# A change to a kernel

A Trainium2 kernel in raw Bass. Each change is traced through the code before it is run; then its result is given, and at the end why.

## The inputs

From the reference program:

~~~python
kernel_name = 'mk_gnn_preln_d1_gnn_r64_d209f4'
_drawn_inputs = setup_inputs
def setup_inputs(seed: int=0):
    np.random.seed(seed)
    _w = jnp.asarray
    def _rec_inputs():
        import jax
        import jax.numpy as jnp
        _gk = jax.random.key(seed)
        x = -0.0001126 + 1 * jax.random.normal(jax.random.fold_in(_gk, 1), (50000, 256), jnp.float32)
        src = jax.random.randint(jax.random.fold_in(_gk, 2), (12500,), 0, 50000, jnp.int32)
        dst = jax.random.randint(jax.random.fold_in(_gk, 3), (12500,), 0, 50000, jnp.int32)
        _o = jnp.argsort(dst, stable=True)
        src = src[_o]
        dst = dst[_o]
        edge_type_8 = jax.random.randint(jax.random.fold_in(_gk, 12), (12500,), 0, 8, jnp.int32)
        return (x, src, dst, edge_type_8)
    x, src, dst, edge_type_8 = _rec_inputs()
    def _L0_gnn_setup():
        import jax, jax.numpy as jnp
        import numpy as np
        N = 30000
        E = 9375
        FIN = 256
        FOUT = 256
        R = 8
        key = jax.random.key(seed)
        ks = jax.random.split(key, 6)
        x = jax.random.normal(ks[0], (N, FIN), dtype=jnp.float32)
        W = jax.random.normal(ks[1], (R, FIN, FOUT), dtype=jnp.float32) * (1.0 / np.sqrt(FIN))
        W_root = jax.random.normal(ks[2], (FIN, FOUT), dtype=jnp.float32) * (1.0 / np.sqrt(FIN))
        bias = jax.random.normal(ks[3], (FOUT,), dtype=jnp.float32) * 0.01
        edge_index = jax.random.randint(ks[4], (2, E), 0, N, dtype=jnp.int64)
        edge_type = jax.random.randint(ks[5], (E,), 0, R, dtype=jnp.int64)
        return {'x': x, 'W': W, 'W_root': W_root, 'bias': bias, 'edge_index': edge_index, 'edge_type': edge_type}
    _L0_gnn_all = _L0_gnn_setup()
    _L0_gnn_in = {k: v for k, v in _L0_gnn_all.items() if k in ('W', 'W_root', 'bias')}
    del _L0_gnn_all
    return {'x': x, 'src': src, 'dst': dst, 'edge_type_8': edge_type_8, 'L0_gnn_W': _L0_gnn_in['W'], 'L0_gnn_W_root': _L0_gnn_in['W_root'], 'L0_gnn_bias': _L0_gnn_in['bias']}
def setup_inputs(seed=0):
    import zlib
    import numpy as np
    out = dict(_drawn_inputs(seed))
    spreads = {}
    factors = {'L0_gnn_bias': 8.0}
    for name, (base, spread) in spreads.items():
        noise = np.random.default_rng([zlib.crc32(name.encode()), seed]).standard_normal(out[name].shape)
        drawn = base * np.exp(spread * noise) if base else spread * noise
        out[name] = jnp.asarray(drawn.astype(out[name].dtype))
    for name, factor in factors.items():
        out[name] = (out[name] * factor).astype(out[name].dtype)
    return out
~~~

## The kernel

This version passes the check below. Parts that the changes do not touch are left out, as marked.

~~~python
from contextlib import ExitStack
import concourse.bass as bass
from concourse import mybir
F32 = mybir.dt.float32
F32R = mybir.dt.float32r
BF16 = mybir.dt.bfloat16
I32 = mybir.dt.int32
ALU = mybir.AluOpType
ACT = mybir.ActivationFunctionType
AX_X = mybir.AxisListType.X
P = 128
DENSE, PAIRS = 4, 2
XRING = 9
MSLOTS, MTILES = 5, 6
ASLOTS, ATILES = 7, 4
PSLOTS = 4
# ... lines 17 to 19 left out
SORT_BLOCKS = 10
AHEAD0, AHEAD = 5, 2
BATCH = 5
RING = 2 * SORT_BLOCKS
PRE, SORT, LINK, MSG, BRIDGE, AGG, ROOT = range(7)
# ... lines 25 to 30 stand in the diff
def cdiv(a, b):
    return -(-a // b)
def wait(eng, sem, value):
# ... lines 34 to 40 stand in the diff
        self.agg = not dense and step.kind == AGG
        self.tile = None if dense else step.nth * step.edge_tiles + 2 * pair
class Step:
    def __init__(self, plan, s):
        self.s = s
        self.kind = max(k for k in range(7) if plan.first[k] <= s)
        self.nth = s - plan.first[self.kind]
        self.xslot, self.x_landed = s % XRING, 16 * (s // XRING + 1)
        self.edge_tiles = {MSG: MTILES, AGG: ATILES}.get(self.kind, 0)
        self.tiles = DENSE + self.edge_tiles
        ring = {MSG: MSLOTS, AGG: ASLOTS}.get(self.kind, 1)
        self.slot, self.turn = self.nth % ring, self.nth // ring
        self.gx = MTILES * self.slot
        self.gm = AGG_M[self.slot % ASLOTS]
class Plan:
    def __init__(self, n, f, e, r):
        self.N, self.F, self.E, self.R = n, f, e, r
        self.GROUP = P * DENSE
        self.STEPS = cdiv(n, self.GROUP)
        self.BLOCK = P - 1
        self.FULL = cdiv(e, self.BLOCK)
        self.BLOCKS = cdiv(self.FULL, ATILES) * ATILES
        self.TILES = cdiv((e + r * (P - 1)) // P, MTILES) * MTILES
        assert self.BLOCKS % SORT_BLOCKS == 0
        lengths = [PRE_STEPS, self.BLOCKS // SORT_BLOCKS, LINK_STEPS, self.TILES // MTILES, BRIDGE_STEPS,
                   self.BLOCKS // ATILES]
        lengths.append(self.STEPS - sum(lengths))
# ... lines 68 to 83 stand in the diff
        return self.steps[s] if 0 <= s < self.STEPS else None
    def job(self, n):
        return self.jobs[n] if 0 <= n < len(self.jobs) else None
def build(nc, x, src, dst, etype, W, W_root, bias, out):
    N, F = x.shape
    R = W.shape[0]
    E = src.shape[0]
    KC = F // P
    pl = Plan(N, F, E, R)
    BLOCK, BLOCKS, TILES, STEPS = pl.BLOCK, pl.BLOCKS, pl.TILES, pl.STEPS
    SORT0, LINK0, MSG0, BRIDGE0, AGG0, ROOT0 = (pl.first[k] for k in (SORT, LINK, MSG, BRIDGE, AGG, ROOT))
    COLS = TILES + BLOCKS
    MSTEPS, ASTEPS = BRIDGE0 - MSG0, ROOT0 - AGG0
# ... lines 97 to 104 stand in the diff
        def sb(name, shape, dt=F32):
            return ctx.enter_context(nc.sbuf_tensor(name, shape, dt))
        early = ExitStack()
        def pre(name, shape, dt=F32):
            return early.enter_context(nc.sbuf_tensor(name, shape, dt))
        def ps(name, shape, dt=F32):
            return ctx.enter_context(nc.psum_tensor(name, shape, dt))
        def sem(name):
            return ctx.enter_context(nc.semaphore(name))
        msgs = nc.dram_tensor("msgs", [TILES * P, F], F32, kind="Internal").ap()
        dsts = nc.dram_tensor("dsts", [BLOCKS, P], F32, kind="Internal").ap()
        wr_sb = sb("wr_sb", [P, KC, F])
        wr_a = sb("wr_a", [P, KC, F], F32R)
        wr_b = sb("wr_b", [P, KC, F], F32R)
        ident = sb("ident", [P, P])
# ... lines 120 to 125 stand in the diff
        wcol = sb("wcol", [P, BLOCKS])
        gidx = sb("gidx", [P, COLS], I32)
        midx = sb("midx", [P, BLOCKS], I32)
        oidx = sb("oidx", [P, BLOCKS], I32)
        packs_i = sb("packs_i", [1, MSTEPS], I32)
        need_i = sb("need_i", [1, 2, BLOCKS], I32)
        xr = [sb(f"xr{u}", [P, DENSE, F]) for u in range(XRING)]
        gs = sb("gs", [P, GTILES, F])
        smat = [sb(f"smat{u}", [P, ATILES, P]) for u in range(2)]
        raw = [sb(f"raw{u}", [P, DENSE + MTILES, 3]) for u in range(2)]
        std = [sb(f"std{u}", [P, DENSE + MTILES]) for u in range(2)]
        rstd = [sb(f"rstd{u}", [P, DENSE + MTILES]) for u in range(4)]
        nmean = [sb(f"nmean{u}", [P, DENSE + MTILES]) for u in range(4)]
        h = [sb(f"h{v}", [P, 2, F]) for v in range(2)]
        whole = ExitStack()
        hT = [whole.enter_context(nc.sbuf_tensor(f"hT{v}", [P, 2 * KC, P], F32)) for v in range(2)]
# ... lines 142 to 151 stand in the diff
        iota_f = pre("iota_f", [P, P])
        line_i = pre("line_i", [P, 1], I32)
        line_f = pre("line_f", [P, 1])
        types_i = pre("types_i", [P, R], I32)
        types = pre("types", [P, R])
        bias3 = pre("bias3", [P, F])
        bres = pre("bres", [P, F])
        rowd_i = pre("rowd_i", [BLOCKS, P + 1], I32)
# ... lines 160 to 179 left out
        coll = pre("coll", [P, BLOCKS])
# ... lines 181 to 183 left out
        tile_type = pre("tile_type", [1, TILES])
        packs = pre("packs", [1, 2, TILES // 2])
        need = pre("need", [1, 2, BLOCKS])
        link_col = pre("link_col", [BLOCKS, 4, R])
# ... lines 188 to 195 stand in the diff
        psT = [ps(f"psT{v}", [P, 2 * KC, P]) for v in range(2)]
        psO = [ps(f"psO{v}", [P, 2, F]) for v in range(PSLOTS)]
        psR = ps("psR", [P, 512])
        psP = ps("psP", [P, 512])
        s_fill = sem("s_fill")
        s_pool = sem("s_pool")
        s_eps = sem("s_eps")
# ... lines 203 to 208 stand in the diff
        s_warm = sem("s_warm")
        rows_made = sem("rows_made")
        s_c = sem("s_c")
        s_pp = sem("s_pp")
        s_pv = sem("s_pv")
        s_cols = sem("s_cols")
        s_lane = sem("s_lane")
        s_tile = sem("s_tile")
        s_perm = sem("s_perm")
        s_gidx = sem("s_gidx")
        s_turned = sem("s_turned")
# ... lines 220 to 227 stand in the diff
        g_in = [sem(f"g_in{u}") for u in range(MSLOTS)]
        a_in = [sem(f"a_in{t}") for t in range(ASTEPS)]
        m_in = [sem(f"m_in{u}") for u in range(ASLOTS)]
        m_out = [sem(f"m_out{u}") for u in range(MSLOTS)]
# ... lines 232 to 240 left out
        hb_ready = sem("hb_ready")
        wa_ready = sem("wa_ready")
        wb_ready = sem("wb_ready")
        prods = sem("prods")
        joins = sem("joins")
        fin_d = sem("fin_d")
        fin_e = sem("fin_e")
# ... lines 248 to 256 left out
            r0 = min(st.s * pl.GROUP, LASTROW)
            return t[r0:r0 + pl.GROUP, :].rearrange("(p j) f -> p (j f)", p=P)
        def flat(t):
# ... lines 260 to 265 stand in the diff
            if st.kind == MSG:
                return gs[:, st.gx + 2 * q:st.gx + 2 * q + 2, :]
            b = st.nth * ATILES + 2 * q
            return orow[:, b:b + 2, :]
        @block.sync
        def _(sp):
            LAST = pl.FULL - 1
            TAIL = E - (BLOCK * LAST - 1)
            def load_list(row, lst, width, signal):
                body = bass.AP(tensor=lst.tensor, offset=BLOCK - 1, ap=[[BLOCK, LAST - 1], [1, width]])
                sp.dma_start(row[1:LAST, 0:width], body).then_inc(signal, 16)
                sp.dma_start(row[0:1, 1:width], lst[0:width - 1].rearrange("(a c) -> a c", a=1)).then_inc(signal, 16)
                sp.dma_start(row[LAST:LAST + 1, 0:TAIL],
                             lst[E - TAIL:E].rearrange("(a c) -> a c", a=1)).then_inc(signal, 16)
            def load_x(s):
                sp.dma_start(flat(xr[s % XRING]), node_rows(x, pl.step(s))).then_inc(x_in[s % XRING], 16)
            sp.wait_ge(s_fill, 1)
            b1 = bias.rearrange("(a c) -> a c", a=1)
            for j in range(3):
                sp.dma_start(bias3[32 * j:32 * j + 1, :], b1).then_inc(s_bias, 16)
            sp.wait_ge(s_fill, 4)
            load_list(rowt_i, etype, P, s_ltype)
            load_x(1)
# ... lines 289 to 300 stand in the diff
            def relay(st):
                sp.wait_ge(x_out[st.xslot], st.x_landed)
                sp.sem_inc(rows_out, 1)
                if st.s + XRING < STEPS:
                    load_x(st.s + XRING)
            for st in pl.steps:
                sp.wait_ge(fin_d, PAIRS * (st.s + 1))
                if st.s == STEPS - 1:
                    relay(pl.step(st.s - 1))
                sp.dma_start(node_rows(out, st), flat(xr[st.xslot])).then_inc(x_out[st.xslot], 16)
                if st.kind == MSG:
                    sp.wait_ge(fin_e, last_edge(st))
                    sp.dma_start(msgs[st.nth * MTILES * P:(st.nth + 1) * MTILES * P, :].rearrange("(k p) f -> p k f", k=MTILES),
                                 gs[:, st.gx:st.gx + MTILES, :]).then_inc(m_out[st.slot], 16)
                if st.s == MSG0 + 1:
                    sp.wait_ge(s_dst, 1)
                    sp.dma_start(dsts[:, :], rowe[:, :]).then_inc(s_dsts, 16)
                if st.s == BRIDGE0:
                    sp.wait_ge(s_dsts, 16)
                    for t in range(2):
                        spread_dst(pl.step(AGG0 + t))
                if st.kind == AGG and st.s + 2 < ROOT0:
                    sp.wait_ge(fin_e, last_edge(st))
                    spread_dst(pl.step(st.s + 2))
                if 0 < st.s < STEPS - 1:
                    relay(pl.step(st.s - 1))
            relay(pl.step(STEPS - 1))
        @block.gpsimd
        def _(pool):
            G = nc.gpsimd
            G.memset(bias3[:, :], 0.0).then_inc(s_fill, 1)
            G.memset(rowt_i[:, :], R).then_inc(s_fill, 1)
            G.memset(rows_i[:, :], 0).then_inc(s_fill, 1)
            G.memset(rowd_i[:, :], PAD).then_inc(s_fill, 1)
            G.memset(eps[:, :], EPS).then_inc(s_eps, 1)
            G.memset(ident[:, :], 0.0).then_inc(s_pool, 1)
            G.memset(ones_all[:, :], 1.0).then_inc(s_pool, 1)
            G.memset(ones_agg[:, :], 1.0).then_inc(s_pool, 1)
            G.iota(iota_i[:, :], [[1, P]], base=0, channel_multiplier=0).then_inc(s_pool, 1)
            G.iota(types_i[:, :], [[1, R]], base=0, channel_multiplier=0).then_inc(s_pool, 1)
            G.memset(upper[:, :], 0.0).then_inc(s_pool, 1)
            G.memset(ones[:, :], 1.0).then_inc(s_pool, 1)
            G.memset(notfirst[:, :], 1.0).then_inc(s_pool, 1)
            G.iota(line_i[:, :], [[0, 1]], base=0, channel_multiplier=1).then_inc(s_line, 1)
            pool.wait_ge(s_pool, 8)
            G.affine_select(out=ident[:, :], in_=ident[:, :], compare_op=ALU.not_equal, fill=1.0,
                            base=0, pattern=[[-1, P]], channel_multiplier=1).then_inc(s_pool, 1)
            G.memset(ones_agg[:, 0:1], 0.0).then_inc(s_pool, 1)
# ... lines 349 to 363 stand in the diff
                    G.indirect_dma_start(
                        out=gs[:, st.gx + k, :], out_offset=None, in_=x[:, :],
                        in_offset=bass.IndirectOffsetOnAxis(ap=gidx[:, c:c + 1], axis=0)).then_inc(g_in[st.slot], 16)
            def gather_block(b):
                G.indirect_dma_start(
                    out=orow[:, b, :], out_offset=None, in_=x[:, :],
                    in_offset=bass.IndirectOffsetOnAxis(ap=gidx[:, TILES + b:TILES + b + 1], axis=0)
                ).then_inc(a_in[b // ATILES], 16)
            def gather_m(st):
                for k in range(ATILES):
                    c = st.nth * ATILES + k
                    G.indirect_dma_start(
                        out=gs[:, st.gm + k, :], out_offset=None, in_=msgs[:, :],
                        in_offset=bass.IndirectOffsetOnAxis(ap=midx[:, c:c + 1], axis=0)).then_inc(m_in[st.slot], 16)
            pool.wait_ge(s_gidx, 1)
            for s in range(MSG0, BRIDGE0):
                st = pl.step(s)
                wait(pool, m_out[st.slot], 16 * st.turn)
# ... lines 382 to 388 stand in the diff
                        gather_block(b)
            fetched = min(AHEAD * (MSTEPS - AHEAD0), free_after_sort)
            pool.wait_ge(fin_e, last_edge(pl.step(BRIDGE0 - 1)))
# ... lines 392 to 397 left out
            for u in range(MSLOTS):
                pool.wait_ge(m_out[u], 16 * sum(1 for i in range(MSTEPS) if i % MSLOTS == u))
            pool.sem_inc(fetches, 1)
            for t in range(ASLOTS):
                gather_m(pl.step(AGG0 + t))
            for s in range(AGG0, ROOT0):
                if s >= AGG0 + 1 and s - 1 + ASLOTS < ROOT0:
                    pool.wait_ge(fin_e, last_edge(pl.step(s - 1)))
                    pool.sem_inc(fetches, 1)
                    gather_m(pl.step(s - 1 + ASLOTS))
# ... lines 408 to 410 left out
            for b in range(pl.FULL):
                if b % ATILES == 0:
                    pool.wait_ge(fin_e, last_edge(pl.step(AGG0 + b // ATILES)))
                steps_needed = G.value_load(need_i[0:1, 1, b:b + 1], min_val=1, max_val=STEPS)
                pool.wait_ge(rows_out, steps_needed)
                pool.sem_inc(fetches, 1)
                G.indirect_dma_start(
                    out=out[:, :], out_offset=bass.IndirectOffsetOnAxis(ap=oidx[:, b:b + 1], axis=0),
# ... lines 419 to 421 left out
        def _(act):
            A = nc.scalar
            A.dma_start(flat(xr[0]), node_rows(x, pl.step(0))).then_inc(x_in[0], 16)
            A.dma_start(wr_sb[:, :, :], W_root.rearrange("(k p) f -> p k f", p=P)).then_inc(s_wr, 16)
            act.wait_ge(s_eps, 1)
            A.activation(warm[:, :], eps[:, :], ACT.Sqrt).then_inc(s_warm, 1)
            def deviations(st):
                n, u = st.tiles, st.s % 2
                act.wait_ge(stats, st.s + 1)
                A.activation(std[u][:, 0:n], raw[u][:, 0:n, 2], ACT.Sqrt, scale=1.0 / F,
                             bias=eps[:, 0:1]).then_inc(std_ready, 1)
            def norm(j):
                st, u = j.step, j.step.s % 4
                if j is st.jobs[0]:
                    act.wait_ge(ln_ready, st.s + 1)
                wait(act, turned, j.n - 1)
                for c in range(2):
                    t = 2 * j.pair + c
                    rows1 = xr[st.xslot][:, t, :] if j.dense else edge_x(st, j.pair)[:, c, :]
                    t += 0 if j.dense else DENSE
                    ins = A.activation(h[j.n % 2][:, c, :], rows1, ACT.Relu,
                                       scale=rstd[u][:, t:t + 1], bias=nmean[u][:, t:t + 1])
                ins.then_inc(normed, 1)
            def evacuate(j):
                act.wait_ge(turned, j.n + 1)
                wait(act, prods, j.n - 1)
                into = hT_a if j.split else hT
                A.activation(into[j.n % 2][:, :, :], psT[j.n % 2][:, :, :], ACT.Copy).then_inc(hT_ready, 1)
            def carry_on(j, c):
                b = j.tile + c + 1
                if b == BLOCKS:
                    return
                to = pl.step(AGG0 + b // ATILES)
                if b % ATILES == 0:
# ... lines 456 to 470 stand in the diff
            deviations(pl.step(1))
            act.wait_ge(s_wr, 16)
            A.activation(wr_a[:, :, :], wr_sb[:, :, :], ACT.Copy).then_inc(wa_ready, 1)
            for st in pl.steps:
                after_edges = st.s > 0 and pl.step(st.s - 1).kind in EDGES
                nxt, far = pl.step(st.s + 1), pl.step(st.s + 2)
                if after_edges and st.kind not in EDGES:
                    deviations(nxt)
                for i, j in enumerate(st.jobs):
                    for back_by in (2, 1):
                        old = pl.job(j.n - 1 - back_by)
# ... lines 482 to 492 stand in the diff
                    deviations(far)
        @block.vector
        def _(dve):
            V = nc.vector
            chain, pe_done = [0], [0]
            def link(ins):
                chain[0] += 1
                ins.then_inc(s_c, 1)
# ... lines 501 to 504 left out
            def to_pe(ins):
                ins.then_inc(s_pv, 1)
            def bn(st, pairs):
                for q in pairs:
                    if q == 0:
                        dve.wait_ge(x_in[st.xslot], st.x_landed)
                    if q == PAIRS:
                        if st.kind == MSG:
                            dve.wait_ge(g_in[st.slot], 16 * MTILES * (st.turn + 1))
                        else:
                            dve.wait_ge(a_in[st.nth], 16 * ATILES)
                    rows2 = xr[st.xslot][:, 2 * q:2 * q + 2, :] if q < PAIRS else edge_x(st, q - PAIRS)
                    ins = V.bn_stats(raw[st.s % 2][:, 2 * q:2 * q + 2, :].rearrange("p t c -> p (t c)"),
                                     rows2.rearrange("p t f -> p f t"))
                    if q == st.tiles // 2 - 1:
                        ins.then_inc(stats, 1)
            def scales(st):
# ... lines 522 to 525 left out
                ins = V.scalar_tensor_tensor(out=nmean[u][:, 0:n], in0=raw[st.s % 2][:, 0:n, 1], scalar=-1.0,
                                             in1=rstd[u][:, 0:n], op0=ALU.mult, op1=ALU.mult)
                if st.kind == AGG:
                    ins.then_inc(nm_ready, 1)
                    dve.wait_ge(nm_ready, st.nth + 1)
                    V.memset(rstd[u][0:1, DENSE:n], 0.0)
                    ins = V.memset(nmean[u][0:1, DENSE:n], 0.0)
                ins.then_inc(ln_ready, 1)
            def all_pairs(st):
                return range(st.tiles // 2)
            def bias_parts():
                dve.wait_ge(s_bias, 48)
                link(V.tensor_copy(bias_rows[:, :], bias3[:, :]))
                link(V.tensor_tensor(bres[:, :], bias3[:, :], bias_rows[:, :], ALU.subtract))
                V.tensor_copy(bias_rows[32:64, :], bres[32:64, :])
                link(V.tensor_copy(bias_rows[64:P, :], bres[64:P, :]))
                link(V.tensor_tensor(bres[64:P, :], bres[64:P, :], bias_rows[64:P, :], ALU.subtract))
                V.tensor_copy(bias_rows[64:P, :], bres[64:P, :]).then_inc(rows_made, 1)
            def take_types():
# ... lines 545 to 547 left out
                tb = rowt[:, :].rearrange("b (a j) -> b a j", a=1).broadcast_to([BLOCKS, R, P])
                yb = types[0:BLOCKS, :].rearrange("b (r a) -> b r a", a=1).broadcast_to([BLOCKS, R, P])
                link(V.tensor_tensor(by_type(onehot), tb, yb, ALU.is_equal))
# ... lines 551 to 553 left out
            def type_starts():
# ... lines 555 to 560 left out
                link(V.tensor_tensor(total[:, 4, :], total[:, 3, :], total[:, 2, :], ALU.subtract))
# ... lines 562 to 564 left out
            def places():
                ob = total[0:BLOCKS, 5, :].rearrange("b (r a) -> b r a", a=1).broadcast_to([BLOCKS, R, P])
# ... lines 567 to 581 left out
            def take_columns():
                from_pe()
                V.tensor_copy(coll[:, :], psP[:, 0:BLOCKS]).then_inc(s_cols, 1)
                link(V.tensor_copy(colq[:, :], psP[:, BLOCKS:2 * BLOCKS]))
                link(V.tensor_copy(cols_[:, :], psP[:, 2 * BLOCKS:3 * BLOCKS]))
            first_tasks = (take_types, rank_types, type_starts, places, own_places, take_sources, split_places, take_columns)
# ... lines 588 to 593 stand in the diff
            def take_sorted():
                dve.wait_ge(s_perm, BLOCKS)
                V.tensor_copy(gidx[:, 0:TILES], psR[:, 0:TILES]).then_inc(s_gidx, 1)
            def types_of_tiles():
# ... lines 598 to 601 left out
            def pack_types():
                from_pe()
                link(V.tensor_copy(tile_type[:, :], psP[0:1, 0:TILES]))
# ... lines 605 to 608 left out
                part = packs[:, 1, 0:MSTEPS]
                link(V.scalar_tensor_tensor(out=part, in0=three[:, 2, :], scalar=float(R * R), in1=three[:, 1, :],
                                            op0=ALU.mult, op1=ALU.add))
                link(V.scalar_tensor_tensor(out=part, in0=part, scalar=float(R * R), in1=three[:, 0, :],
                                            op0=ALU.mult, op1=ALU.add))
                V.tensor_copy(packs_i[:, :], part).then_inc(s_types, 1)
            def take_destinations():
                dve.wait_ge(s_ldst, 48)
                link(V.tensor_copy(rowd[:, :], rowd_i[:, :]))
# ... lines 618 to 620 left out
            def destination_rows():
                link(V.tensor_tensor(rowx[:, :], rowd[:, 0:P], rowd[:, 1:P + 1], ALU.is_equal))
# ... lines 623 to 626 left out
            def destination_columns():
                from_pe()
                V.tensor_copy(gidx[:, TILES:COLS], psP[:, 0:BLOCKS]).then_inc(s_turned, 1)
# ... lines 630 to 632 left out
            def same_rows():
                sb8 = rowx[:, 0:P - 1].rearrange("b (a j) -> b a j", a=1).broadcast_to([BLOCKS, R, P - 1])
# ... lines 635 to 642 left out
            def run_ends():
                link(V.tensor_copy(link_col[:, 0, :], by_type(rank)[:, :, P - 1]))
                link(V.tensor_copy(link_col[:, 1, :], by_type(back)[:, :, 1]))
                link(V.tensor_copy(link_col[:, 2, :], rowx[:, 0:1].broadcast_to([BLOCKS, R])))
# ... lines 647 to 692 left out
            msg_tasks = {0: take_destinations, 1: destination_rows, 2: destination_columns, 3: same_rows,
                         4: forward_runs, 5: backward_runs, 6: run_ends, 7: join_blocks, 8: forward_joined,
                         9: backward_joined, 10: own_counts, 11: weights, 12: take_weights, 13: steps_needed}
            def select(st):
                dve.wait_ge(d_in[st.nth % 2], 16 * (st.nth // 2 + 1))
                for k in range(ATILES):
                    b = st.nth * ATILES + k
                    ins = V.tensor_scalar(smat[st.nth % 2][:, k, :], smat[st.nth % 2][:, k, :], cold[:, b:b + 1],
                                          wcol[:, b:b + 1], ALU.is_equal, ALU.mult)
                ins.then_inc(s_ready, 1)
            def split(j):
                if j and j.split:
                    dve.wait_ge(hT_ready, j.n + 1)
                    wait(dve, prods, j.n - 1)
                    V.tensor_tensor(hT_b[j.n % 2][:, :, :], psT[j.n % 2][:, :, :], hT_a[j.n % 2][:, :, :].bitcast(F32),
                                    ALU.subtract).then_inc(hb_ready, 1)
            def finish(j):
                st, v = j.step, j.n % PSLOTS
                if j.dense:
                    dve.wait_ge(prods, j.n + 1)
# ... lines 713 to 718 stand in the diff
                    else:
                        dve.wait_ge(joins, BLOCKS)
# ... lines 721 to 726 stand in the diff
            bn(pl.step(0), range(PAIRS))
            bias_parts()
            scales(pl.step(0))
            dve.wait_ge(s_pool, 12)
            bn(pl.step(1), range(PAIRS))
            scales(pl.step(1))
            for st in pl.steps:
                nxt, far = pl.step(st.s + 1), pl.step(st.s + 2)
                after_edges = st.s > 0 and pl.step(st.s - 1).kind in EDGES
                if st.s == AGG0:
# ... lines 737 to 756 stand in the diff
                    scales(nxt)
                if st.kind == PRE:
                    first_tasks[2 * st.nth]()
                if st.s == LINK0:
                    take_sorted()
                sort = (2 * (st.s + 1 - SORT0), 2 * (st.s + 1 - SORT0) + 1) if nxt and nxt.kind == SORT else ()
                if st.kind == SORT:
                    for c in sort[:1]:
                        one_hot_tiles(c)
                if far:
                    bn(far, all_pairs(far))
                split(pl.job(st.jobs[0].n + 1))
                finish(st.jobs[0])
                if st.kind == PRE:
                    first_tasks[2 * st.nth + 1]()
                    for c in sort[:1]:
                        one_hot_tiles(c)
                if st.s == 0:
                    dve.wait_ge(wa_ready, 1)
                    V.tensor_tensor(wr_b[:, :, :], wr_sb[:, :, :], wr_a[:, :, :].bitcast(F32),
# ... lines 777 to 782 stand in the diff
                    pack_types()
                if far:
                    scales(far)
                split(pl.job(st.jobs[1].n + 1))
                finish(st.jobs[1])
                if nxt and nxt.kind == AGG:
                    select(nxt)
        @block.tensor
        def _(pe):
            MM = nc.tensor.matmul
# ... lines 793 to 796 left out
            def count_types():
                from_dve()
                rowtot = total[0:BLOCKS, 0, :]
                MM(psP[0:BLOCKS, 0:R], upper[0:BLOCKS, 0:BLOCKS], rowtot, start=True, stop=True)
                MM(psP[:, 16:16 + R], ones[0:BLOCKS, :], rowtot, start=True, stop=True).then_inc(s_pp, 1)
            def turn_rows(*rows_):
                from_dve()
                for i, row in enumerate(rows_):
                    ins = nc.tensor.transpose(psP[:, i * BLOCKS:(i + 1) * BLOCKS], row, ident[0:BLOCKS, 0:BLOCKS])
                ins.then_inc(s_pp, 1)
            def turn_types():
                from_dve()
                nc.tensor.transpose(psP[0:1, 0:TILES], tile_col[0:TILES, :], ident[0:TILES, 0:TILES]).then_inc(s_pp, 1)
            def turn_ends():
                from_dve()
                for c in range(4):
                    ins = nc.tensor.transpose(psP[0:R, c * BLOCKS:(c + 1) * BLOCKS], link_col[:, c, :],
                                              ident[0:BLOCKS, 0:BLOCKS])
                ins.then_inc(s_pp, 1)
            def turn_carries():
                from_dve()
                for c in range(2):
                    ins = nc.tensor.transpose(psR[0:BLOCKS, c * R:(c + 1) * R], carry_row[:, 4 + c, :], ident[0:R, 0:R])
                ins.then_inc(s_pp, 1)
            def turn_weights():
                from_dve()
                nc.tensor.transpose(psP[:, 0:BLOCKS], roww[:, :], ident[0:BLOCKS, 0:BLOCKS])
                nc.tensor.transpose(psP[0:1, BLOCKS:2 * BLOCKS], rowd[:, P - 1:P],
                                    ident[0:BLOCKS, 0:BLOCKS]).then_inc(s_pp, 1)
# ... lines 826 to 832 stand in the diff
                pe.wait_ge(normed, j.n + 1)
                wait(pe, hT_ready, j.n - 1)
                old = pl.job(j.n - 2)
                if old and old.split:
                    pe.wait_ge(hb_ready, old.k + 1)
                for t in range(2):
                    for k in range(KC):
                        ins = nc.tensor.transpose(psT[j.n % 2][:, t * KC + k, :], h[j.n % 2][:, t, k * P:(k + 1) * P],
                                                  ident[:, :])
                ins.then_inc(turned, 1)
# ... lines 843 to 849 stand in the diff
                v, u = j.n % PSLOTS, j.n % 2
                pe.wait_ge(hT_ready, j.n + 1)
# ... lines 852 to 872 stand in the diff
                        pe.wait_ge(wb_ready, 1)
                    if i == 2:
                        pe.wait_ge(hb_ready, j.k + 1)
                    for t in range(2):
                        for k in range(KC):
                            ins = MM(psO[v][:, t, :], left[u][:, t * KC + k, :], right[:, k, :], start=False,
                                     stop=(not j.agg and i == len(terms) - 1 and t == 1 and k == KC - 1),
                                     skip_group_check=True)
                ins.then_inc(prods, 1)
                if j.agg:
                    join(j, 0)
            def join(j, c):
                st, b = j.step, j.tile + c
                if b % ATILES == 0:
                    pe.wait_ge(s_ready, st.nth + 1)
                    pe.wait_ge(m_in[st.slot], 16 * ATILES * (st.turn + 1))
                pe.wait_ge(carry, b + 1)
                MM(psO[j.n % PSLOTS][:, c, :], smat[st.nth % 2][:, b % ATILES, :], gs[:, st.gm + b % ATILES, :],
                   start=False, stop=True, skip_group_check=True).then_inc(joins, 1)
            pe.wait_ge(s_pool, 12)
            turn(pl.job(0))
            pe.wait_ge(s_wr, 16)
            pe.wait_ge(rows_made, 1)
            types_now = []
            for st in pl.steps:
                sort = range(st.nth * SORT_BLOCKS, (st.nth + 1) * SORT_BLOCKS) if st.kind == SORT else ()
                if st.kind == MSG:
                    types_now = types_of(st)
                for b in sort[:SORT_BLOCKS // 2]:
                    permute(b)
                for i, j in enumerate(st.jobs):
                    if pl.job(j.n + 1):
                        turn(pl.job(j.n + 1))
                    product(j, types_now)
                    before = pl.job(j.n - 1)
                    if before and before.agg:
# ... lines 909 to 915 left out
                    if i == 2 and st.kind == MSG:
                        if st.nth == 2:
                            turn_rows(rowg[:, :], rowp[:, :], rowo[:, :], rowd[:, 0:P])
                        if st.nth == 7:
                            turn_ends()
                        if st.nth == 8:
                            turn_carries()
                        if st.nth == 12:
# ... lines 924 to 943 left out
~~~

## The check

Each version is built for the chip and then run in the instruction-level simulator with its race detector on. The run must end, and the outputs must be finite and agree with the reference within bounds. A version can fail by a data race, a semaphore race, a deadlock, NaN or inf, wrong values, a read of memory that it has not written, or a refusal by the build. The simulator fills memory that was never written with NaN and refuses most reads of bytes that still belong to an earlier tile.

## Change 1, to the kernel above

~~~diff
--- before.py
+++ after.py
@@ -25,6 +25,8 @@
 EDGES = (MSG, AGG)
 ORDER = {MSG: "EDEDE", AGG: "EDED"}
 SPLIT = {PRE: (), SORT: (1,), LINK: (0, 1), MSG: (0, 1), BRIDGE: (0, 1), AGG: (0, 1), ROOT: (0, 1)}
+SEEDED_EDGES = (0,)
+SEEDED = {PRE: (), SORT: (0, 1), LINK: (0, 1), MSG: (0, 1), BRIDGE: (0, 1), AGG: (0, 1), ROOT: (1,)}
 PRE_STEPS, LINK_STEPS, BRIDGE_STEPS = 4, 6, 4
 GTILES = MSLOTS * MTILES
 AGG_M = (0, 4, 8, 12, 16, 20, 24)
@@ -34,7 +36,8 @@
     if value > 0:
         eng.wait_ge(sem, value)
 class Job:
-    def __init__(self, n, step, pair, dense, number, k, split):
+    def __init__(self, n, step, pair, dense, number, k, split, b, seeded):
+        self.b, self.seeded = b, seeded
         self.n, self.step, self.pair, self.dense, self.split, self.k = n, step, pair, dense, split, k
         self.d = number if dense else None
         self.e = None if dense else number
@@ -68,16 +71,18 @@
         assert min(lengths) > 0
         self.first = [sum(lengths[:k]) for k in range(len(lengths) + 1)]
         self.steps = [Step(self, s) for s in range(self.STEPS)]
-        self.jobs, dense, edges, split = [], 0, 0, 0
+        self.jobs, dense, edges, split, seeds = [], 0, 0, 0, 0
         for st in self.steps:
             st.jobs, count = [], [0, 0]
             for c in ORDER.get(st.kind, "DD"):
                 is_dense = c == "D"
                 pair = count[is_dense]
                 count[is_dense] += 1
-                halves = pair in SPLIT[st.kind] if is_dense else True
-                j = Job(len(self.jobs), st, pair, is_dense, dense if is_dense else edges, split, halves)
+                halves = pair in SPLIT[st.kind] if is_dense else st.kind == AGG
+                j = Job(len(self.jobs), st, pair, is_dense, dense if is_dense else edges, split, halves,
+                        seeds, pair in SEEDED[st.kind] if is_dense else st.kind == AGG and pair in SEEDED_EDGES)
                 dense, edges, split = dense + is_dense, edges + (not is_dense), split + halves
+                seeds += j.seeded
                 st.jobs.append(j)
                 self.jobs.append(j)
     def step(self, s):
@@ -97,8 +102,6 @@
     LASTROW = N - pl.GROUP
     PAD = N + 10000
     FLAT = R * P
-    WPARTS = 4
-    WPART = KC * R * F // WPARTS
     assert F == 2 * P and PAD + 1 < (1 << 16) and TILES <= P and BLOCKS <= P and R == 1 << TYPE_BITS
     ctx = ExitStack()
     with ctx:
@@ -120,6 +123,8 @@
         eps = sb("eps", [P, 1])
         warm = sb("warm", [P, 1])
         bias_rows = sb("bias_rows", [P, F], BF16)
+        bias_two = sb("bias_two", [P, 2, F])
+        bias_agg = sb("bias_agg", [P, 2, F])
         ones_all = sb("ones_all", [P, P], BF16)
         ones_agg = sb("ones_agg", [P, P], BF16)
         cold = sb("cold", [P, BLOCKS])
@@ -142,10 +147,9 @@
         whole.close()
         hT_a = [sb(f"hT_a{v}", [P, 2 * KC, P], F32R) for v in range(2)]
         hT_b = [sb(f"hT_b{v}", [P, 2 * KC, P], F32R) for v in range(2)]
-        w_sb = pre("w_sb", [P, KC * R * F])
         lanes = pre("lanes", [P, RING, P])
         tiles1 = pre("tiles1", [P, RING, TILES])
-        under_sort = KC * R * F + RING * (P + TILES)
+        under_sort = RING * (P + TILES)
         upper = pre("upper", [P, P])
         ones = pre("ones", [P, P])
         iota_i = pre("iota_i", [P, P], I32)
@@ -188,8 +192,7 @@
         link_row = pre("link_row", [R, 4, BLOCKS])
         carry_row = pre("carry_row", [R, 6, BLOCKS])
         roww = pre("roww", [BLOCKS, P])
-        w_a = pre("w_a", [P, KC * R * F], F32R)
-        w_b = pre("w_b", [P, KC * R * F], F32R)
+        w_sb = pre("w_sb", [P, KC * R * F])
         early.close()
         orow = sb("orow", [P, BLOCKS, F])
         free_after_sort = under_sort // F
@@ -203,6 +206,9 @@
         s_wr = sem("s_wr")
         s_w = sem("s_w")
         s_bias = sem("s_bias")
+        s_btwo = sem("s_btwo")
+        s_lane0 = sem("s_lane0")
+        seeds = sem("seeds")
         s_ltype = sem("s_ltype")
         s_lsrc = sem("s_lsrc")
         s_ldst = sem("s_ldst")
@@ -220,8 +226,6 @@
         s_types = sem("s_types")
         s_need = sem("s_need")
         s_weights = sem("s_weights")
-        s_rounded = sem("s_rounded")
-        s_halved = sem("s_halved")
         s_line = sem("s_line")
         x_in = [sem(f"x_in{u}") for u in range(XRING)]
         x_out = [sem(f"x_out{u}") for u in range(XRING)]
@@ -260,6 +264,8 @@
             return t[:, :, :].rearrange("p a b -> p (a b)")
         def by_type(t):
             return t[:, 0:FLAT].rearrange("b (r j) -> b r j", r=R)
+        def lanes_on_dve(c):
+            return c % 8 == 7
         def last_edge(st):
             return max(j.e for j in st.jobs if not j.dense) + 1
         def edge_x(st, q):
@@ -289,12 +295,15 @@
             load_list(rows_i, src, P, s_lsrc)
             for s in range(2, 5):
                 load_x(s)
+            for t in range(2):
+                sp.dma_start(bias_two[:, t, :], b1.broadcast_to([P, F])).then_inc(s_btwo, 16)
+                sp.dma_start(bias_agg[:, t, :], b1.broadcast_to([P, F])).then_inc(s_btwo, 16)
+            load_list(rowd_i, dst, P + 1, s_ldst)
+            for s in range(5, XRING):
+                load_x(s)
             for k in range(KC):
                 sp.dma_start(w_sb[:, k * R * F:(k + 1) * R * F].rearrange("p (r o) -> p r o", r=R),
                              W[:, k * P:(k + 1) * P, :].rearrange("r p o -> p r o")).then_inc(s_w, 16)
-            for s in range(5, XRING):
-                load_x(s)
-            load_list(rowd_i, dst, P + 1, s_ldst)
             def spread_dst(st):
                 rows4 = dsts[st.nth * ATILES:(st.nth + 1) * ATILES, :].rearrange("k e -> (k e)").rearrange("(a c) -> a c", a=1)
                 sp.dma_start(flat(smat[st.nth % 2]), rows4.broadcast_to([P, ATILES * P])).then_inc(d_in[st.nth % 2], 16)
@@ -349,15 +358,12 @@
             G.affine_select(out=upper[:, :], in_=upper[:, :], compare_op=ALU.is_ge, fill=1.0,
                             base=0, pattern=[[-1, P]], channel_multiplier=1).then_inc(s_pool, 1)
             G.memset(by_type(notfirst)[:, :, 0:1], 0.0).then_inc(s_pool, 1)
-            for c in range(WPARTS):
-                pool.wait_ge(s_rounded, c + 1)
-                part = slice(c * WPART, (c + 1) * WPART)
-                G.tensor_tensor(w_b[:, part], w_sb[:, part], w_a[:, part].bitcast(F32), ALU.subtract).then_inc(s_halved, 1)
             pool.wait_ge(s_cols, 1)
             for b in range(BLOCKS):
-                wait(pool, s_perm, b + 1 - RING)
-                G.tensor_scalar(lanes[:, b % RING, :], iota_f[:, :], coll[:, b:b + 1], None,
-                                ALU.is_equal).then_inc(s_lane, 1)
+                if not lanes_on_dve(b // BATCH):
+                    wait(pool, s_perm, b + 1 - RING)
+                    G.tensor_scalar(lanes[:, b % RING, :], iota_f[:, :], coll[:, b:b + 1], None,
+                                    ALU.is_equal).then_inc(s_lane, 1)
             def gather_x(st):
                 for k in range(MTILES):
                     c = st.nth * MTILES + k
@@ -382,7 +388,6 @@
                 gather_x(st)
                 if st.nth == AHEAD0 - 1:
                     pool.wait_ge(s_turned, 3)
-                    pool.wait_ge(s_halved, WPARTS)
                     pool.sem_inc(fetches, 1)
                 if st.nth >= AHEAD0:
                     for b in range(AHEAD * (st.nth - AHEAD0), min(AHEAD * (st.nth + 1 - AHEAD0), free_after_sort)):
@@ -456,15 +461,14 @@
                     act.wait_ge(m_in[to.slot], 16 * ATILES * (to.turn + 1))
                 act.wait_ge(joins, b)
                 A.activation(gs[0:1, to.gm + b % ATILES, :], psO[j.n % PSLOTS][0:1, c, :], ACT.Copy).then_inc(carry, 1)
-            def take_message(j):
-                if j and not j.dense and not j.agg:
-                    act.wait_ge(prods, j.n + 1)
-                    A.activation(edge_x(j.step, j.pair), psO[j.n % PSLOTS][:, :, :], ACT.Copy).then_inc(fin_e, 1)
-            def round_weights(c):
-                if c == 0:
-                    act.wait_ge(s_w, 16 * KC)
-                A.activation(w_a[:, c * WPART:(c + 1) * WPART], w_sb[:, c * WPART:(c + 1) * WPART],
-                             ACT.Copy).then_inc(s_rounded, 1)
+            def seed(j):
+                if not j or not j.seeded:
+                    return
+                if j.b == 0:
+                    act.wait_ge(s_lane0, 1)
+                old = pl.job(j.n - PSLOTS)
+                act.wait_ge(fin_d if old.dense else fin_e, (old.d if old.dense else old.e) + 1)
+                A.activation(psO[j.n % PSLOTS][:, :, :], (bias_agg if j.agg else bias_two)[:, :, :], ACT.Copy).then_inc(seeds, 1)
             deviations(pl.step(0))
             for j in pl.step(0).jobs:
                 norm(j)
@@ -482,11 +486,9 @@
                         if old and old.agg:
                             carry_on(old, back_by - 1)
                     evacuate(j)
-                    take_message(pl.job(j.n - 2))
+                    seed(pl.job(j.n + 1))
                     if pl.job(j.n + 2):
                         norm(pl.job(j.n + 2))
-                    if 2 <= st.s < 4:
-                        round_weights(2 * (st.s - 2) + i)
                     if i == 0 and after_edges and st.kind in EDGES:
                         deviations(nxt)
                 if far and st.kind not in EDGES:
@@ -588,6 +590,8 @@
             def one_hot_tiles(c):
                 for b in range(c * BATCH, (c + 1) * BATCH):
                     wait(dve, s_perm, b + 1 - RING)
+                    if lanes_on_dve(c):
+                        V.tensor_scalar(lanes[:, b % RING, :], iota_f[:, :], coll[:, b:b + 1], None, ALU.is_equal)
                     ins = V.tensor_scalar(tiles1[:, b % RING, :], iota_f[:, 0:TILES], colq[:, b:b + 1], cols_[:, b:b + 1],
                                           ALU.is_equal, ALU.mult)
                 ins.then_inc(s_tile, 1)
@@ -713,6 +717,9 @@
                     rows2 = xr[st.xslot][:, 2 * j.pair:2 * j.pair + 2, :]
                     V.scalar_tensor_tensor(out=rows2, in0=psO[v][:, :, :], scalar=0.0, in1=rows2,
                                            op0=ALU.max, op1=ALU.add).then_inc(fin_d, 1)
+                elif st.kind == MSG:
+                    dve.wait_ge(prods, j.n + 1)
+                    V.tensor_copy(edge_x(st, j.pair), psO[v][:, :, :]).then_inc(fin_e, 1)
                 else:
                     if j.tile + 2 < BLOCKS:
                         dve.wait_ge(carry, j.tile + 3)
@@ -721,6 +728,9 @@
                     rows2 = edge_x(st, j.pair)
                     V.scalar_tensor_tensor(out=rows2, in0=psO[v][:, :, :], scalar=0.0, in1=rows2,
                                            op0=ALU.max, op1=ALU.add).then_inc(fin_e, 1)
+            def clear_lane():
+                dve.wait_ge(s_btwo, 64)
+                V.memset(bias_agg[0:1, :, :], 0.0).then_inc(s_lane0, 1)
             dve.wait_ge(s_pool, 5)
             link(V.tensor_copy(iota_f[:, :], iota_i[:, :]))
             link(V.tensor_copy(types[:, :], types_i[:, :]))
@@ -737,20 +747,21 @@
                     dve.wait_ge(m_in[st.slot], 16 * ATILES)
                     V.memset(gs[0:1, st.gm, :], 0.0).then_inc(carry, 1)
                 if st.kind in EDGES:
-                    pieces = list(all_pairs(far))
+                    pieces = iter(all_pairs(far))
                     for i, j in enumerate(st.jobs):
+                        last = i == len(st.jobs) - 1
                         split(pl.job(j.n + 1))
                         if i == 1 and after_edges:
                             scales(nxt)
-                        if j.dense:
+                        if j.dense or st.kind == MSG:
                             finish(j)
-                        if i < len(pieces):
-                            bn(far, pieces[i:i + 1] if i < len(st.jobs) - 1 else pieces[i:])
+                        if not last:
+                            bn(far, [q for q, _ in zip(pieces, range(2 if i == len(st.jobs) - 2 else 1))])
                         if j.dense and st.kind == AGG:
                             finish(pl.job(j.n - 1))
-                        if i == 2 and nxt.kind == AGG:
+                        if i == 0 and nxt.kind == AGG:
                             select(nxt)
-                        if i == 3 and st.kind == MSG and st.nth in msg_tasks:
+                        if last and st.kind == MSG and st.nth in msg_tasks:
                             msg_tasks[st.nth]()
                     continue
                 if after_edges:
@@ -777,6 +788,8 @@
                                     ALU.subtract).then_inc(wb_ready, 1)
                 for c in sort[1:]:
                     one_hot_tiles(c)
+                if st.s == 2:
+                    clear_lane()
                 if st.s == LINK0 + 1:
                     types_of_tiles()
                 if st.s == LINK0 + 2:
@@ -826,7 +839,8 @@
             def permute(b):
                 if b % BATCH == 0:
                     pe.wait_ge(s_tile, b // BATCH + 1)
-                pe.wait_ge(s_lane, b + 1)
+                if not lanes_on_dve(b // BATCH):
+                    pe.wait_ge(s_lane, 1 + sum(1 for o in range(b) if not lanes_on_dve(o // BATCH)))
                 MM(psR[:, 0:TILES], lanes[:, b % RING, :], tiles1[:, b % RING, :],
                    start=(b == 0), stop=(b == BLOCKS - 1)).then_inc(s_perm, 1)
             def turn(j):
@@ -843,7 +857,7 @@
             def types_of(st):
                 if st.s == MSG0:
                     pe.wait_ge(s_types, 1)
-                    pe.wait_ge(s_halved, WPARTS)
+                    pe.wait_ge(s_w, 16 * KC)
                 pack = nc.tensor.value_load(packs_i[0:1, st.nth:st.nth + 1], min_val=0, max_val=(1 << TYPE_BITS * MTILES) - 1)
                 return [(pack >> (TYPE_BITS * e)) & (R - 1) for e in range(MTILES)]
             def product(j, types_now):
@@ -852,21 +866,20 @@
                 old = pl.job(j.n - PSLOTS)
                 if old:
                     pe.wait_ge(fin_d if old.dense else fin_e, (old.d if old.dense else old.e) + 1)
+                if j.seeded:
+                    pe.wait_ge(seeds, j.b + 1)
                 if not j.dense and not j.agg:
-                    for i, (left, right) in enumerate(((hT_a, w_a), (hT_a, w_b), (hT_b, w_a))):
-                        if i == 2:
-                            pe.wait_ge(hb_ready, j.k + 1)
-                        for t in range(2):
-                            r = types_now[2 * j.pair + t]
-                            for k in range(KC):
-                                ins = MM(psO[v][:, t, :], left[u][:, t * KC + k, :], right[:, bass.ds(r * F + k * R * F, F)],
-                                         start=(i == 0 and t == 0 and k == 0), stop=(i == 2 and t == 1 and k == KC - 1),
-                                         skip_group_check=True)
+                    for t in range(2):
+                        r = types_now[2 * j.pair + t]
+                        for k in range(KC):
+                            ins = MM(psO[v][:, t, :], hT[u][:, t * KC + k, :], w_sb[:, bass.ds(r * F + k * R * F, F)],
+                                     start=(t == 0 and k == 0), stop=(t == 1 and k == KC - 1), skip_group_check=True)
                     ins.then_inc(prods, 1)
                     return
-                MM(psO[v][:, :, :], (ones_agg if j.agg else ones_all)[:, :],
-                   bias_rows[:, :].rearrange("p (a f) -> p a f", a=1).broadcast_to([P, 2, F]),
-                   start=True, stop=False, skip_group_check=True)
+                if not j.seeded:
+                    MM(psO[v][:, :, :], (ones_agg if j.agg else ones_all)[:, :],
+                       bias_rows[:, :].rearrange("p (a f) -> p a f", a=1).broadcast_to([P, 2, F]),
+                       start=True, stop=False, skip_group_check=True)
                 terms = ((hT_a, wr_a), (hT_a, wr_b), (hT_b, wr_a)) if j.split else ((hT, wr_sb),)
                 for i, (left, right) in enumerate(terms):
                     if i == 1 and j.k == 0:
~~~

### Trace

1. The hunks in order, no judgement.
 - `SEEDED`, `SEEDED_EDGES`, and `Job.b`/`seeded`: which jobs get their bias from ScalarE. MSG edge jobs lose `split`.
 - `WPARTS`, `w_a`, `w_b`, `s_rounded`, `s_halved` go. `w_sb` moves to the end of the early stack, and `under_sort` shrinks.
 - `bias_two`, `bias_agg`, `s_btwo`, `s_lane0`, `seeds` are new.
 - sync: four bias broadcasts, and the loads reordered.
 - gpsimd: the weight halves go, and `lanes` skips chunks with `c % 8 == 7`.
 - scalar: `take_message` and `round_weights` go, `seed(pl.job(j.n + 1))` comes.
 - vector: some `lanes` tiles, the MSG copy in `finish`, `clear_lane`, and a new distribution of `bn(far, ...)` through an iterator. `select` and the MSG tasks move.
 - tensor: `permute` counts, `s_w` wait, plain fp32 message product, seeded products without the bias matmul.

2. Sizes. E=12500 gives FULL=99 and BLOCKS=100. TILES = cdiv(13516//128=105, 6)*6 = 108. MSTEPS=18, ASTEPS=25.
 Permanent tensors as printed come to about 95,600 B per partition. With `orow` at 102,400 B and the added 4,096 B the total is about 202,100 B, against about 208 KiB (212,992 B) usable. The early side loses 32 KiB. Space holds.

3. Does an early `orow` gather touch `w_sb` while messages are computed? `under_sort` = 20*(128+108) = 4720 floats, so `free_after_sort` = 18 blocks (4608 floats), all under `lanes`/`tiles1`. Trips: nth=5 fetches blocks 0,1; nth=13 fetches 16,17; nth=14 is `range(18, 18)`, empty. `fetched` = min(26, 18) = 18. The pool waits `s_gidx`, which follows `s_perm` = 100, so those rings are idle. The blocks that cover `w_sb` follow `pool.wait_ge(fin_e, last_edge(pl.step(BRIDGE0 - 1)))`. With `s_halved` gone, PE gets the weights through `pe.wait_ge(s_w, 16 * KC)` = 32, both loads.

4. `hT` and `hT_a` share bytes. MSG edges now use `hT`. `evacuate` waits `prods` for job n-2, which itself waited `hb_ready` when split, so the reuse of either name is ordered. `turn` waits `hb_ready` only for a split `old`, with `k` counted over split jobs only. The fp32 operands `hT` and `w_sb` match in type.

5. Seeding and written-bits. ScalarE writes do not set the bits, as the Trainium skill's PSUM page states, so a seed survives only where a matmul set them before. PRE has 8 unseeded jobs; each bias matmul covers all 512 columns of its bank, so all four `psO` banks have their bits set. A MSG product starts with `start` at t=0,k=0 and then covers both halves, leaving all bits set. `seed` waits for the finish of job n-4, and PE waits `seeds`. Values: `bias_agg` partition 0 is cleared, as `ones_agg[:, 0:1]` was zero. `clear_lane` waits `s_btwo` = 64, all four DMAs, before `s_lane0`. The adds are sound.

6. Can seeding an AGG edge cycle? ACT at job j0+3 first issues `carry_on(E0, 1)`, then seeds j0+4 after `fin_e` of E0. That finish needs `carry` tile+3, just issued, and joins already issued by PE. No cycle from that wait.

7. Lanes on DVE. Blocks 35-39 and 75-79 are written before `tiles1` of the same block, after `wait(dve, s_perm, b + 1 - RING)`, and PE gets them through `s_tile`. For b=40 PE waits `s_lane` 1+35 = 36, and the pool's increment for b=40 is its 36th. The counts agree.

8. MSG `finish` on DVE waits `prods` and increments `fin_e`; all `fin_e` increments now come from DVE in job order.

9. The `bn` distribution. `pieces = iter(all_pairs(far))`, then `[q for q, _ in zip(pieces, range(2 if i == len(st.jobs) - 2 else 1))]`. Does `zip` leave the iterator right after the pieces it returned? Python's `zip` asks its first argument before its second. With `range(1)`: first round takes 0 from `pieces` and 0 from the range, yielding q=0. Second round takes 1 from `pieces`, then finds the range exhausted and stops. Pair 1 is consumed and lost.

10. Run for st MSG, far MSG: range(5), five jobs. i=0 returns 0, drops 1. i=1 returns 2, drops 3. i=2 returns 4. i=3 returns nothing. Pairs 1 and 3 of `raw` keep the statistics of the step two before (the first two MSG steps got theirs from LINK steps by `bn(far, all_pairs(far))`). Those are finite but wrong. `q == st.tiles // 2 - 1` = 4 was issued, so `stats` still rises and the waits for `x_in` (q=0) and `g_in` (q=2) remain.

11. Run for st = BRIDGE0-2, far = BRIDGE0: four dense tiles, range(2). i=0 returns 0 and drops 1. i=1 onwards return nothing. The increment belongs to q == 4//2-1 = 1, which is never issued. So `stats` stops at BRIDGE0, the count through step BRIDGE0-1.

12. Who waits? In step BRIDGE0-1, ACT runs `deviations(nxt)` after job 0, with `act.wait_ge(stats, st.s + 1)` for BRIDGE0, that is BRIDGE0+1. Could a later `bn` fill the count? At BRIDGE0-1 the far step is BRIDGE0+1, also two pairs, and its q=1 is dropped too. DVE at i=1 of BRIDGE0-1 runs `scales(nxt)`, which consumes the `std_ready` result; its wait line is left out. Even if DVE did not stop there, its `split` calls need `hT_ready` from an ACT that no longer moves. No increment can arrive, and ACT waits for ever.

13. Remaining places: `select(nxt)` at i=0 applies only with nxt AGG and waits `d_in`. In AGG steps, far AGG has range(4): 0 and 2 are returned, 3 is lost, the same missing increment, were it reached.

14. Ranking. The stale statistics in MSG come earlier but are finite, raise no race and would only be seen by comparing outputs at the end. The missing `stats` increment is certain on every schedule and keeps the run from ending. The forecast is that the kernel hangs at the approach to BRIDGE0, with ScalarE waiting on `stats`.

Verdict before the run: it deadlocks (chance of passing: 3 in 100).

### Result

The version deadlocked.

~~~text
DeadlockException: Deadlock detected!
simulate(): machine quiescent with 6 timeline(s) still parked — deadlock:
  Core 0: ACT waits for DVE, DVE waits for ACT.
  Core 0: ACT is stuck at I-4248 (Activation, kernel.py:436): stats (Sem188) is 38 and must be >= 39. DVE I-7059 (BNStats, kernel.py:519) would add 1, but comes 17 instructions after I-7029, where DVE is stuck; 32 more instructions would add to it.
  Core 0: DVE is stuck at I-7029 (EventSemaphore, just before kernel.py:711): hT_ready (Sem195) is 126 and must be >= 127. ACT I-4251 (Activation, kernel.py:454) would add 1, but comes 2 instructions after I-4248, where ACT is stuck; 173 more instructions would add to it.
  Core 0: PE is stuck at I-12726 (EventSemaphore, just before kernel.py:891): hT_ready (Sem195) is 126 and must be >= 127. ACT I-4251 (Activation, kernel.py:454) would add 1, but comes 2 instructions after I-4248, where ACT is stuck; 173 more instructions would add to it.
  Core 0: PL is stuck at I-1230 (EventSemaphore, just before kernel.py:374): fin_e (Sem202) is 51 and must be >= 54. DVE I-7032 (TensorCopy, kernel.py:722) would add 1, but comes 2 instructions after I-7029, where DVE is stuck; 52 more instructions would add to it.
  Core 0: SP is stuck at I-299 (DMACopy, kernel.py:319): fin_d (Sem201) is 74 and must be >= 76. DVE I-7040 (TensorScalarPtr, kernel.py:718) would add 1, but comes 6 instructions after I-7029, where DVE is stuck; 121 more instructions would add to it.
~~~

## Trying a fix

Steps 9, 11 and 12 found it: `stats` is 38 where ScalarE needs 39 for BRIDGE0, and DVE then waits for `hT_ready` 127. A repair must leave unreturned pairs in `pieces`; asking the range first does so at every use.

~~~diff
--- before.py
+++ after.py
@@ -757,5 +757,5 @@
                             finish(j)
                         if not last:
-                            bn(far, [q for q, _ in zip(pieces, range(2 if i == len(st.jobs) - 2 else 1))])
+                            bn(far, [q for _, q in zip(range(2 if i == len(st.jobs) - 2 else 1), pieces)])
                         if j.dense and st.kind == AGG:
                             finish(pl.job(j.n - 1))
~~~

The exhausted range now stops `zip` before it takes another pair. MSG steps issue 1+1+1+2 pairs, AGG steps 1+1+2, and a dense far step gets both of its two, so each step increments `stats` once. No memory is added. The AGG phase has not run yet: its ScalarE seeds, early `select` and carry chain could hide a second fault, though their waits show no cycle on paper. Chance of passing: 86 in 100.

The patched version passed the check.

The run confirms that each step now issues all its `bn` pairs and increments `stats`, and that the AGG phase, which the forecast left open, ends with right values in the simulator; the patched version was not run on a chip. The patch cures the fault, adds no wait and gives up nothing of the change. No other printed line deals out work with `zip`. No run tested the other hunks alone.

## Why change 1 failed

The rule is Python's: `zip` draws from its first argument before it asks the second, so here the shared iterator must stand after the range that runs out. Before the change, `pieces` was a list cut by `pieces[i:i + 1]` and, at the last job, `pieces[i:]`, so no pair could be lost. The instruction is missing from the program itself, so by the code's semaphore waits a chip would hang too (not run).

The trace in hindsight. The forecast before the run was right. Steps 9, 11 and 12 decided it: the swallowed pair, the increment tied to q=1, and ScalarE's wait.

Step 10 is false in "keep the statistics of the step two before". Pairs 1 and 3 are dropped in every MSG step's trip for a MSG `far`, so from step 22 on `raw` holds those pairs from steps 20 and 21; that is two steps back only for 22 and 23.

Step 12 named a left-out wait in `scales`, but its conclusion did not need it: VectorE in fact stopped earlier, at i=0, in the printed `split`. The stale MSG statistics that steps 10 and 14 named no longer arise in the patched version. Its pass also bears out the seeding, the lanes, the sharing of `hT` and the space, as far as the simulator goes.

To carry over. When a change deals work out of a shared iterator with `zip`, check which argument is asked first, and run by hand the trip whose last item carries the semaphore increment, with the shortest list included.
